# A change to a kernel

A Trainium2 kernel in Tile for eight cores. Each change is traced through the code before it is run; then its result is given, and at the end why.

## The inputs

From the reference program:

~~~python
kernel_name = 'mk_macaron_d1_jaxref_r8_1ba0fc'
_drawn_inputs = setup_float32
def setup_float32(seed: int=0):
    np.random.seed(seed)
    _w = jnp.asarray
    def _L0_attn_setup():
        import jax, jax.numpy as jnp
        import numpy as np
        DIM = 128
        HEADS = 16
        DIM_HEAD = 64
        INNER = HEADS * DIM_HEAD
        EPS = 1e-10
        def safe_softmax(s):
            m = jnp.max(s, axis=-1, keepdims=True)
            e = jnp.exp(s - m)
            return e / (jnp.sum(e, axis=-1, keepdims=True) + EPS)
        key = jax.random.key(0)
        ks = jax.random.split(key, 6)
        B, N = (4, 256)
        x = jax.random.normal(ks[0], (B, N, DIM), dtype=jnp.float32)
        s_in = 1.0 / np.sqrt(DIM)
        s_inner = 1.0 / np.sqrt(INNER)
        Wq = jax.random.uniform(ks[1], (INNER, DIM), jnp.float32, -s_in, s_in)
        Wk = jax.random.uniform(ks[2], (INNER, DIM), jnp.float32, -s_in, s_in)
        Wv = jax.random.uniform(ks[3], (INNER, DIM), jnp.float32, -s_in, s_in)
        Wo = jax.random.uniform(ks[4], (DIM, INNER), jnp.float32, -s_inner, s_inner)
        bo = jax.random.uniform(ks[5], (DIM,), jnp.float32, -s_inner, s_inner)
        return {'x': x, 'Wq': Wq, 'Wk': Wk, 'Wv': Wv, 'Wo': Wo, 'bo': bo}
    _L0_attn_in = _L0_attn_setup()
    def _L0_ffn_setup():
        import jax, jax.numpy as jnp
        import numpy as np
        TOP_K = 8
        key = jax.random.key(0)
        k0, k1, k2, k3, k4 = jax.random.split(key, 5)
        B, S, D, E, F = (4, 256, 128, 64, 96)
        scale = 0.02
        return {'hidden_states': jax.random.normal(k0, (B, S, D), dtype=jnp.float32), 'gate_w': jax.random.normal(k1, (E, D), dtype=jnp.float32) * scale, 'gate_proj': jax.random.normal(k2, (E, D, F), dtype=jnp.float32) * scale, 'up_proj': jax.random.normal(k3, (E, D, F), dtype=jnp.float32) * scale, 'down_proj': jax.random.normal(k4, (E, F, D), dtype=jnp.float32) * scale}
    _L0_ffn_in = _L0_ffn_setup()
    _d = {'L0_attn_x': _L0_attn_in['x'], 'L0_attn_Wq': _L0_attn_in['Wq'], 'L0_attn_Wk': _L0_attn_in['Wk'], 'L0_attn_Wv': _L0_attn_in['Wv'], 'L0_attn_Wo': _L0_attn_in['Wo'], 'L0_attn_bo': _L0_attn_in['bo'], 'L0_ffn_gate_w': _L0_ffn_in['gate_w'], 'L0_ffn_gate_proj': _L0_ffn_in['gate_proj'], 'L0_ffn_up_proj': _L0_ffn_in['up_proj'], 'L0_ffn_down_proj': _L0_ffn_in['down_proj']}
    _x0 = _d['L0_attn_x']
    _d['L0_attn_x'] = jax.random.normal(jax.random.fold_in(jax.random.key(0), 1), (16, 256, 128), dtype=_x0.dtype)
    del _x0
    return _d
def setup_float32(seed=0):
    import zlib
    import numpy as np
    out = dict(_drawn_inputs(seed))
    spreads = {}
    factors = {'L0_attn_Wq': 4.633,
     'L0_attn_Wk': 4.598,
     'L0_attn_bo': 2.804,
     'L0_ffn_gate_w': 8.0,
     'L0_ffn_gate_proj': 8.0,
     'L0_ffn_up_proj': 8.0,
     'L0_ffn_down_proj': 8.0}
    for name, (base, spread) in spreads.items():
        noise = np.random.default_rng([zlib.crc32(name.encode()), seed]).standard_normal(out[name].shape)
        drawn = base * np.exp(spread * noise) if base else spread * noise
        out[name] = jnp.asarray(drawn.astype(out[name].dtype))
    for name, factor in factors.items():
        out[name] = (out[name] * factor).astype(out[name].dtype)
    return out
def setup_inputs():
    return {k: jnp.asarray(v).astype(jnp.bfloat16) for k, v in setup_float32(0).items()}
~~~

## The kernel

This version passes the check below.

~~~python
from itertools import islice, zip_longest
from concourse import mybir
import concourse.bass as bass
from concourse.masks import make_identity
ACT = mybir.ActivationFunctionType
ALU = mybir.AluOpType
AX = mybir.AxisListType
ET = mybir.EngineType
BF = mybir.dt.bfloat16
F32 = mybir.dt.float32
PSUM = bass.MemoryType.PSUM
NCORES = 8
E, F, D = 64, 96, 128
NJ, NC3 = 16, 3
LN_EPS = 1e-5
SM_EPS = 1e-10
def input_shard_spec():
    return {"L0_attn_x": (("core_a", "core_b", "hbm"), None, None)}
def kernel(tc, ins, outs):
    nc = tc.nc
    out = outs[0][:, :, :]
    ins = {k: v[tuple(slice(None) for _ in v.shape)] for k, v in ins.items()}
    x_in = ins["L0_attn_x"]
    wg_in = ins["L0_ffn_gate_proj"]
    wu_in = ins["L0_ffn_up_proj"]
    wd_in = ins["L0_ffn_down_proj"]
    with (
        tc.sbuf_pool(name="const", bufs=1) as cp,
        tc.sbuf_pool(name="work", bufs=2) as wp,
        tc.tile_pool(name="psA", bufs=6, space=PSUM) as psA,
        tc.tile_pool(name="psY", bufs=2, space=PSUM) as psY,
        tc.manual_schedule(engines={ET.SP, ET.Activation}),
    ):
        def spdma(out, in_):
            return nc.sync.dma_start(out=out, in_=in_)
        xb = cp.tile([128, 2, 2, D], BF, name="xb")
        for b in range(2):
            spdma(xb[:, b], x_in[b].rearrange("(p c) d -> p c d", c=2))
        gwn = cp.tile([E, D], BF, name="gwn")
        spdma(gwn[:], ins["L0_ffn_gate_w"][:, :])
        wg = cp.tile([128, E * F], BF, name="wg")
        wu = cp.tile([128, E * F], BF, name="wu")
        wd = cp.tile([128, NJ, NC3 * D], BF, name="wd")
        wd_v = wd_in.rearrange("e f d -> (e f d)").rearrange("(j p q) -> p j q", p=128, q=NC3 * D)
        def load_gu(e0, e1):
            for w, src in ((wg, wg_in), (wu, wu_in)):
                spdma(w[:, e0 * F:e1 * F].rearrange("p (e f) -> p e f", f=F),
                      src[e0:e1].rearrange("e d f -> d e f"))
        def load_d(j0, j1):
            spdma(wd[:, j0:j1], wd_v[:, j0:j1])
        load_gu(0, 4)
        load_gu(4, 12)
        load_gu(12, 24)
        load_gu(24, 32)
        load_d(0, 3)
        load_gu(32, 40)
        warm = cp.tile([128, 1], F32, name="warm")
        nc.vector.memset(warm[:], 0.0)
        nc.scalar.activation(warm[:], warm[:], ACT.Silu)
        id32 = cp.tile([128, 128], F32, name="id32")
        make_identity(nc, id32[:])
        idb = cp.tile([128, 128], BF, name="idb")
        nc.scalar.copy(idb[:], id32[:])
        onec = cp.tile([128, 1], BF, name="onec")
        nc.vector.memset(onec[:], 1.0)
        mhalf = cp.tile([128, 1], F32, name="mhalf")
        nc.vector.memset(mhalf[:], -0.5)
        ones1 = cp.tile([1, 128], BF, name="ones1")
        nc.vector.memset(ones1[:], 1.0)
        vt = [cp.tile([128, 2, 16, 65], BF, name=f"v{b}") for b in range(2)]
        for b in range(2):
            nc.gpsimd.memset(vt[b][:, :, :, 64:65], 1.0)
        gwT = cp.tile([128, E], F32, name="gwT")
        zz = cp.tile([128, 512], BF, name="zz")
        nc.vector.memset(zz[:], 0.0)
        for _ in range(11):
            pz = psA.tile([128, 512], F32, name="pz", tag="a")
            nc.tensor.matmul(pz[:], lhsT=zz[:, 0:128], rhs=zz[:], start=True, stop=True)
        pace = [1]
        def W(k):
            for _ in range(k * pace[0]):
                yield
        NS = 4
        sel = cp.tile([E, 4 * NS, 32], BF, name="sel")
        nc.gpsimd.tensor_copy(sel[:], idb[:E, 0:4 * NS].unsqueeze(2).to_broadcast([E, 4 * NS, 32]))
        def flat(ap):
            return ap.rearrange("p a t -> p (a t)")
        def layernorm(x, xh, C, lw=2):
            st = wp.tile([128, C, 6], F32, name=f"st{C}")
            mv = wp.tile([128, C, 2], F32, name=f"mv{C}")
            for c in range(C):
                nc.vector.bn_stats(st[:, c], x[:, c])
            for c in range(C):
                nc.vector.bn_aggr(mv[:, c], st[:, c])
            rs = wp.tile([128, C], F32, name=f"rs{C}")
            nc.vector.tensor_scalar(rs[:], mv[:, :, 1], LN_EPS, None, ALU.add)
            for k in range(0, C, 2):
                nc.gpsimd.tensor_tensor(out=rs[:, k:k + 2], in0=rs[:, k:k + 2], in1=mhalf[:].to_broadcast([128, 2]),
                                        op=ALU.pow)
            yield from W(lw)
            for c in range(C):
                nc.vector.tensor_scalar(xh[:, c], x[:, c], mv[:, c, 0:1], rs[:, c:c + 1], ALU.subtract, ALU.mult)
        def route_x(x, xT, C, box, lw=2, lx=1):
            xh = wp.tile([128, C, D], F32, name=f"xh{C}")
            yield from layernorm(x, xh, C, lw)
            yield from W(lx)
            xT32 = wp.tile([128, C, 128], F32, name=f"xT32{C}")
            for k in range(0, C, 2):
                pt = psA.tile([128, 2, 128], F32, name="pt", tag="a")
                for c in range(2):
                    nc.tensor.transpose(pt[:, c], xh[:, k + c], id32[:])
                nc.scalar.copy(xT[:, 128 * k:128 * k + 256], flat(pt[:]))
                nc.vector.tensor_copy(xT32[:, k:k + 2], pt[:])
            box.append(xT32)
        def route_w(xT32, C, tagn, post, exp=False, lag=2):
            pl = psA.tile([128, C, E], F32, name="pl", tag="a")
            for c in range(C):
                nc.tensor.matmul(pl[:, c], lhsT=xT32[:, c], rhs=gwT[:], start=True, stop=True)
            lg = wp.tile([128, C, E], F32, name=f"lg{C}")
            nc.vector.tensor_copy(lg[:], pl[:])
            m8 = wp.tile([128, C, 8], F32, name=f"m8{C}")
            lr = wp.tile([128, C, E], F32, name=f"lr{C}")
            nm = wp.tile([128, C], F32, name=f"nm{C}")
            th = wp.tile([128, C, E], F32, name=f"th{C}")
            ee = wp.tile([128, C, E], F32, name=f"ee{C}")
            for c in range(C):
                nc.vector.max(m8[:, c], lg[:, c])
            nc.vector.tensor_scalar(nm[:], m8[:, :, 0], -1.0 if exp else -0.5, None, ALU.mult)
            yield from W(1)
            for c in range(C):
                nc.scalar.activation(th[:, c], lg[:, c], ACT.Exp if exp else ACT.Tanh, bias=nm[:, c:c + 1],
                                     scale=1.0 if exp else 0.5)
                nc.vector.match_replace(lr[:, c], m8[:, c], lg[:, c], -3.0e38)
            nc.vector.tensor_tensor(out=lr[:], in0=lr[:], in1=lg[:], op=ALU.not_equal)
            yield from W(1)
            if exp:
                nc.vector.tensor_tensor(out=ee[:], in0=th[:], in1=lr[:], op=ALU.mult)
            else:
                nc.vector.tensor_scalar(lg[:], th[:], -1.0, 1.0, ALU.mult, ALU.add)
                nc.vector.scalar_tensor_tensor(ee[:], th[:], 1.0, lr[:], ALU.add, ALU.mult)
                for k in range(0, C, 2):
                    nc.vector.reciprocal(lg[:, k:k + 2], lg[:, k:k + 2])
                yield from W(1)
                nc.vector.tensor_tensor(out=ee[:], in0=ee[:], in1=lg[:], op=ALU.mult)
            sm = wp.tile([128, C], F32, name=f"sm{C}")
            nc.vector.tensor_reduce(out=sm[:], in_=ee[:], axis=AX.X, op=ALU.add)
            nc.vector.reciprocal(sm[:], sm[:])
            cw = wp.tile([128, C, E], BF, name=f"cw{C}")
            for c in range(C):
                nc.vector.tensor_scalar(cw[:, c], ee[:, c], sm[:, c:c + 1], 0.5, ALU.mult, ALU.mult)
            yield from W(lag)
            pc = psA.tile([E, C, 128], BF, name="pc", tag="a")
            for c in range(C):
                nc.tensor.transpose(pc[:, c], cw[:, c], idb[:])
            cwT = wp.tile([E, C * 128], BF, name=f"cwT{C}")
            nc.vector.tensor_copy(cwT[:], flat(pc[:]))
            dr = nc.dram_tensor(f"cw_{tagn}", [E, C * 128], BF)
            spdma(dr[:, :], cwT[:])
            post(dr, cwT)
        def spread(dr, wb, j0=0):
            for i in range(4):
                spdma(wb[32 * i:32 * i + 32, j0:], dr[4 * j0 + i::4, :].unsqueeze(0).to_broadcast([32, NJ - j0, 256]))
        def spread_pe(cwT, wb):
            for j in range(0, NS, 2):
                p = psA.tile([128, 2, 256], F32, name="pw2", tag="a")
                for k in range(2):
                    nc.tensor.matmul(p[:, k], lhsT=flat(sel[:, 4 * (j + k):4 * (j + k) + 4]), rhs=cwT[:],
                                     start=True, stop=True)
                nc.vector.tensor_copy(wb[:, j:j + 2], p[:])
        wgv = wg[:].rearrange("p (j i c) -> p j c i", c=NC3, i=128)
        wuv = wu[:].rearrange("p (j i c) -> p j c i", c=NC3, i=128)
        class Ffn:
            def __init__(self, units, xT, wb, y, done, pool_of, sfx="", su_bufs=11, h_bufs=10, early=False):
                self.units, self.xT, self.wb, self.y, self.done = units, xT, wb, y, done
                self.pool_of, self.sfx, self.su_bufs, self.h_bufs, self.early = pool_of, sfx, su_bufs, h_bufs, early
                self.su, self.h = {}, {}
            def gu(self, n, m):
                j, b = self.units[n]
                if m == 0 and n not in self.su:
                    self.su[n] = wp.tile([128, 6, 256], BF, name="su" + self.sfx, bufs=self.su_bufs)
                g = psA.tile([128, 512], F32, name="g", tag="a")
                u = psA.tile([128, 512], F32, name="u", tag="a")
                for w, p in ((wgv, g), (wuv, u)):
                    if b is None:
                        nc.tensor.matmul(p[:], lhsT=w[:, j, m], rhs=self.xT[:], start=True, stop=True)
                    else:
                        for k in range(2):
                            q = 2 * m + k
                            nc.tensor.matmul(p[:, 256 * k:256 * k + 256], lhsT=w[:, 2 * j + q // 3, q % 3],
                                             rhs=self.xT[:, 256 * b:256 * b + 256], start=True, stop=True)
                s = wp.tile([128, 512], BF, name="s", bufs=4)
                nc.scalar.activation(s[:], g[:], ACT.Silu)
                so = flat(self.su[n][:, 2 * m:2 * m + 2])
                if (m == 2 and not (self.early and n < 8 and n % 2)) or (self.early and 3 * n + m < 7):
                    ub = wp.tile([128, 512], BF, name="ub", bufs=3)
                    nc.scalar.copy(ub[:], u[:])
                    (nc.gpsimd if self.early and n < 5 else nc.vector).tensor_mul(so, s[:], ub[:])
                else:
                    nc.vector.tensor_mul(so, s[:], u[:])
            def jb(self, v, i):
                j, b = self.units[v]
                return (j, i) if b is None else (2 * j + i, b)
            def hm(self, v, i):
                jj, bb = self.jb(v, i)
                assert bb + (0 if self.early else 2) in ready
                sv = self.su[v][:, i::2] if self.units[v][1] is None else self.su[v][:, 3 * i:3 * i + 3]
                if (v, i) not in self.h:
                    self.h[v, i] = wp.tile([128, 3, 256], BF, name="h" + self.sfx, bufs=self.h_bufs)
                (nc.gpsimd if self.pool_of(v, i) else nc.vector).tensor_mul(
                    self.h[v, i][:], sv, self.wb[:, bb, jj].unsqueeze(1).to_broadcast([128, 3, 256]))
            def down(self, v, i, c3, t):
                jj, bb = self.jb(v, i)
                if bb not in self.y:
                    self.y[bb] = psY.tile([128, 2, D], F32, name="y", tag="y")
                nc.tensor.matmul(
                    self.y[bb][:, t], lhsT=self.h[v, i][:, c3, 128 * t:128 * t + 128],
                    rhs=wd[:, jj, c3 * D:c3 * D + D],
                    start=(jj == 0 and c3 == 0 and t == 0),
                    stop=(jj == NJ - 1 and c3 == NC3 - 1), skip_group_check=True)
                if jj == NJ - 1 and c3 == NC3 - 1 and t == 1:
                    self.done(bb)
                if c3 == NC3 - 1 and t == 1:
                    del self.h[v, i]
            def run(self, hsched, dlag=0.0, dmin={}):
                N = len(self.units)
                dsched, pool_t = {}, 0.0
                for n in sorted(hsched):
                    for v in hsched[n]:
                        pool_t = max(pool_t, n + 0.3 + (dlag if n < 11 else 0.0))
                        pool_t += 0.7 * (self.pool_of(v, 0) + self.pool_of(v, 1))
                        dsched.setdefault(max(int(pool_t) + 1, dmin.get(v, 0)), []).append(v)
                for n in range(max(max(dsched), N - 1) + 1):
                    downs = [(v, i, c3, t) for v in dsched.get(n, []) for i in range(2)
                             for c3 in range(NC3) for t in range(2)]
                    for m in range(3):
                        if n < N:
                            self.gu(n, m)
                        if m == 0:
                            for v in hsched.get(n, []):
                                self.hm(v, 0)
                                self.hm(v, 1)
                                self.su[v] = None
                        for d in downs[(len(downs) * m) // 3:(len(downs) * (m + 1)) // 3]:
                            self.down(*d)
                        yield
        wnat, wT = {}, {}
        def load_attn_weights():
            for n in ("q", "k", "v"):
                wnat[n] = cp.tile([128, 8, D], BF, name=f"wn{n}")
                spdma(wnat[n][:], ins[f"L0_attn_W{n}"].rearrange("(a p) d -> p a d", p=128))
            wnat["o"] = cp.tile([128, 8, D], BF, name="wno")
            spdma(wnat["o"][:], ins["L0_attn_Wo"].rearrange("p (a d) -> p a d", d=D))
            bo2 = cp.tile([1, 2, D], BF, name="bo2")
            for c in range(2):
                spdma(bo2[:, c], ins["L0_attn_bo"].unsqueeze(0))
            return bo2
        def prep_attn_weights():
            for n in ("q", "k", "v", "o"):
                wT[n] = cp.tile([128, 8, D], BF, name=f"wT{n}")
                for hf in range(2):
                    p = psA.tile([128, 4, D], BF, name="pw", tag="a")
                    for a in range(4):
                        nc.tensor.transpose(p[:, a], wnat[n][:, 4 * hf + a], idb[:])
                    if n == "q":
                        nc.scalar.mul(wT[n][:, 4 * hf:4 * hf + 4], p[:], 0.125)
                    else:
                        nc.scalar.copy(wT[n][:, 4 * hf:4 * hf + 4], p[:])
                    yield
        rl = cp.tile([128, 2, 8, 2, 2], F32, name="rl")
        class Attn:
            def __init__(self, b):
                self.b = b
                self.qk, self.pe, self.o, self.oT = {}, {}, {}, {}
            def pre(self, x):
                b = self.b
                xh = wp.tile([128, 2, D], BF, name="xhb")
                yield from layernorm(x, xh, 2)
                yield from W(1)
                pt = psA.tile([128, 2, 128], BF, name="pta", tag="a")
                for c in range(2):
                    nc.tensor.transpose(pt[:, c], xh[:, c], idb[:])
                self.xT = wp.tile([128, 256], BF, name="xTa")
                nc.vector.tensor_copy(self.xT[:], flat(pt[:]))
                yield from W(1)
                for hp in range(2):
                    self.proj(hp)
                    yield
                for c in range(2):
                    for hf in range(2):
                        self.vproj(c, hf)
                        yield
                self.bias()
                for hp in range(2, 8):
                    self.proj(hp)
                    yield
            def vproj(self, c, hf):
                pv = psA.tile([128, 8, 64], F32, name="pv", tag="a")
                nc.tensor.matmul(flat(pv[:]), lhsT=self.xT[:, 128 * c:128 * c + 128],
                                 rhs=flat(wT["v"][:, 4 * hf:4 * hf + 4]), start=True, stop=True)
                nc.scalar.copy(vt[self.b][:, c, 8 * hf:8 * hf + 8, 0:64], pv[:])
            def bias(self):
                self.po = psY.tile([128, 2, D], F32, name="po", tag="y")
                nc.tensor.matmul(flat(self.po[:]), lhsT=ones1[:], rhs=flat(bo2[:]),
                                 start=True, stop=False, skip_group_check=True)
            def proj(self, hp):
                pqk = psA.tile([128, 2, 256], F32, name="pqk", tag="a")
                nc.tensor.matmul(pqk[:, 0], lhsT=wT["q"][:, hp], rhs=self.xT[:], start=True, stop=True)
                nc.tensor.matmul(pqk[:, 1], lhsT=wT["k"][:, hp], rhs=self.xT[:], start=True, stop=True)
                qk = wp.tile([128, 2, 256], BF, name="qk", bufs=16)
                nc.vector.tensor_copy(qk[:], pqk[:])
                self.qk[hp] = qk
            def scores(self, hp):
                qk = self.qk.pop(hp)
                ss = [psA.tile([128, 2, 256], F32, name=f"s{h}", tag="a") for h in "ab"]
                for kc in range(2):
                    for hh, s in enumerate(ss):
                        r = slice(64 * hh, 64 * hh + 64)
                        nc.tensor.matmul(s[:, kc], lhsT=qk[r, 1, 128 * kc:128 * kc + 128], rhs=qk[r, 0],
                                         start=True, stop=True)
                pe = wp.tile([128, 2, 2, 256], BF, name="pe", bufs=4)
                for hh, s in enumerate(ss):
                    nc.scalar.activation(pe[:, hh], s[:], ACT.Exp)
                self.pe[hp] = pe
            def scores_safe(self, hp):
                qk = self.qk.pop(hp)
                pe = wp.tile([128, 2, 2, 256], BF, name="pe", bufs=4)
                for hh in range(2):
                    r = slice(64 * hh, 64 * hh + 64)
                    s = psA.tile([128, 2, 256], F32, name="sq", tag="a")
                    for qc in range(2):
                        nc.tensor.matmul(s[:, qc], lhsT=qk[r, 0, 128 * qc:128 * qc + 128], rhs=qk[r, 1],
                                         start=True, stop=True)
                    nmx = wp.tile([128, 2], F32, name="nmx")
                    nc.vector.tensor_reduce(out=nmx[:], in_=s[:], axis=AX.X, op=ALU.max)
                    nc.vector.tensor_scalar(nmx[:], nmx[:], -1.0, None, ALU.mult)
                    p = wp.tile([128, 2, 256], BF, name="pq")
                    for qc in range(2):
                        nc.scalar.activation(p[:, qc], s[:, qc], ACT.Exp, bias=nmx[:, qc:qc + 1])
                    pT = psA.tile([128, 2, 256], BF, name="pT", tag="a")
                    for kc in range(2):
                        for qc in range(2):
                            nc.tensor.transpose(pT[:, kc, 128 * qc:128 * qc + 128], p[:, qc, 128 * kc:128 * kc + 128],
                                                idb[:])
                    nc.vector.tensor_copy(pe[:, hh], pT[:])
                self.pe[hp] = pe
            def av(self, hp):
                pe = self.pe.pop(hp)
                pav = psA.tile([128, 2, 2, 65], F32, name="pav", tag="a")
                for hh in range(2):
                    for qc in range(2):
                        for kc in range(2):
                            nc.tensor.matmul(pav[:, qc, hh], lhsT=pe[:, hh, kc, 128 * qc:128 * qc + 128],
                                             rhs=vt[self.b][:, kc, 2 * hp + hh], start=(kc == 0), stop=(kc == 1))
                r = rl[:, self.b, hp].unsqueeze(3)
                nc.vector.tensor_scalar(r, pav[:, :, :, 64:65], SM_EPS, None, ALU.add)
                nc.vector.reciprocal(r, r)
                o = wp.tile([128, 2, 2, 64], BF, name="o", bufs=4)
                nc.vector.tensor_mul(o[:], pav[:, :, :, 0:64], r.to_broadcast([128, 2, 2, 64]))
                self.o[hp] = o
            def outt(self, hp):
                o = self.o.pop(hp)
                pot = psA.tile([128, 2, 128], BF, name="pot", tag="a")
                for qc in range(2):
                    nc.tensor.transpose(pot[:, qc], o[:, qc].rearrange("p h d -> p (h d)"), idb[:])
                oT = wp.tile([128, 2, 128], BF, name="oT", bufs=4)
                nc.scalar.copy(oT[:], pot[:])
                self.oT[hp] = oT
            def outp(self, hp):
                oT = self.oT.pop(hp)
                for qc in range(2):
                    nc.tensor.matmul(self.po[:, qc], lhsT=oT[:, qc], rhs=wT["o"][:, hp],
                                     start=False, stop=(hp == 7), skip_group_check=True)
        x1 = cp.tile([128, 2, 2, D], F32, name="x1")
        x2 = cp.tile([128, 2, 2, D], F32, name="x2")
        x3 = [cp.tile([128, 2, D], BF, name=f"x3{b}") for b in range(2)]
        every = [cp.tile([128, 8, 2 * D], BF, name=f"every{b}") for b in range(4)]
        xTs = [cp.tile([128, 512], BF, name=f"xT{i}") for i in range(2)]
        wbs = [cp.tile([128, 2, NJ, 256], BF, name="wb")] * 2
        jobs = []
        ready = set()
        def drive(main, starts={}, speed=1):
            for k, _ in enumerate(main):
                for f in starts.get(k, []):
                    jobs.append(f())
                for _ in range(speed):
                    for g in list(jobs):
                        if next(g, jobs) is jobs:
                            jobs.remove(g)
        rt = [[], []]
        xr = [route_x(xb[:, b], xTs[0][:, 256 * b:256 * b + 256], 2, rt[b]) for b in range(2)]
        for _ in zip_longest(*xr):
            pass
        pg = psA.tile([128, E], BF, name="pg", tag="a")
        nc.tensor.transpose(pg[:], gwn[:], idb[:E, :E])
        nc.vector.tensor_copy(gwT[:], pg[:])
        drs = []
        def start(b):
            cwTs = []
            yield from route_w(rt[b][0], 2, f"a{b}", lambda dr, c: (drs.append(dr), cwTs.append(c)), lag=3)
            if len(drs) == 2:
                load_gu(40, 48)
                for k in range(2):
                    spread(drs[k], wbs[0][:, k], NS)
                load_d(3, 7)
                load_gu(48, 64)
                load_d(7, 16)
            yield
            spread_pe(cwTs[0], wbs[0][:, b])
            ready.add(b)
        bo2 = None
        def aloads():
            nonlocal bo2
            bo2 = load_attn_weights()
            yield
        att = [Attn(b) for b in range(2)]
        def done1(b):
            nc.vector.tensor_add(x1[:, b], y1[b][:], xb[:, b])
            jobs.append(att[b].pre(x1[:, b]))
        y1 = {}
        units1 = [(j, None) for j in range(4)] + [(j, b) for b in range(2) for j in range(2, 8)]
        hs1 = {5: [0], 6: [1], 7: [2], 8: [3], 9: [4], 10: [5, 6], 11: [7, 8], 12: [9], 13: [10], 14: [11], 15: [12, 13],
               16: [14, 15]}
        ffn1 = Ffn(units1, xTs[0], wbs[0], y1, done1,
                   lambda v, i: (i == 0 or v in (2, 10)) and v not in (9, 14, 15), early=True).run(hs1)
        drive(islice(ffn1, 48), {0: [lambda: start(0), lambda: start(1)], 18: [aloads],
                                 33: [prep_attn_weights]})
        jobs.append(ffn1)
        nc.scalar.activation(warm[:], warm[:], ACT.Exp)
        def route2(b, tag="b"):
            nc.vector.tensor_add(x2[:, b], att[b].po[:], x1[:, b])
            bx = []
            yield from route_x(x2[:, b], xTs[1][:, 256 * b:256 * b + 256], 2, bx, 2 + b, 1 + b)
            yield from W(1 + 2 * b)
            yield from route_w(bx[0], 2, f"{tag}{b}", lambda dr, _: spread(dr, wbs[1][:, b]), exp=(b == 0), lag=2 + 3 * b)
            ready.add(b + 2)
        seq = [(b, hp) for b in range(2) for hp in range(8)]
        def astep(i):
            if i < len(seq):
                att[seq[i][0]].scores(seq[i][1])
            if 1 <= i <= len(seq):
                att[seq[i - 1][0]].av(seq[i - 1][1])
            if 3 <= i < len(seq) + 3:
                att[seq[i - 3][0]].outt(seq[i - 3][1])
            if i >= 4:
                att[seq[i - 4][0]].outp(seq[i - 4][1])
                if seq[i - 4][1] == 7:
                    jobs.append(route2(seq[i - 4][0]))
        def amain():
            for i in range(len(seq)):
                while seq[i][1] not in att[seq[i][0]].qk:
                    yield
                astep(i)
                yield
        def atail():
            for i in range(len(seq), len(seq) + 4):
                astep(i)
                yield
        pace[0] = 2
        drive(amain(), speed=3)
        pace[0] = 1
        ov = out.rearrange("(r b) (p c) d -> b p r c d", b=2, c=2)
        ov = out.rearrange("(r b) (p c) d -> b p r c d", b=2, c=2)
        def send(b, k):
            cc.remote_dma_broadcast_einops(every[k][:], flat(x3[b][:]), remote_sem=cc.sems[k], repeat="R p f -> S p R f")
            cc.wait_inc(cc.sems[k], 16, acquire=[every[k][:]])
            spdma(ov[b], every[k][:].rearrange("p r (c d) -> p r c d", c=2))
        def done2(b):
            nc.vector.tensor_add(x3[b][:], y2[b][:], x2[:, b])
            send(b, b)
        okn = cp.tile([1, 1], mybir.dt.int32, name="okn")
        oks = cp.tile([128, 8], BF, name="oks")
        oka = cp.tile([128, 8, 8], BF, name="oka")
        def check():
            mx = wp.tile([128, 2], F32, name="mx")
            rf = rl[:].rearrange("p b h q k -> p (b h q k)")
            nc.vector.tensor_reduce(out=mx[:, 0:1], in_=rf, axis=AX.X, op=ALU.max)
            nc.vector.tensor_reduce(out=mx[:, 1:2], in_=rf, axis=AX.X, op=ALU.min)
            yield from W(1)
            nc.vector.tensor_scalar(mx[:, 0:1], mx[:, 0:1], 1.0e2, None, ALU.is_le)
            nc.vector.scalar_tensor_tensor(oks[:], mx[:, 1:2].to_broadcast([128, 8]), 1.0e-30,
                                           mx[:, 0:1].to_broadcast([128, 8]), ALU.is_ge, ALU.mult)
            cc.remote_dma_broadcast_einops(oka[:], oks[:], remote_sem=cc.sems[4], repeat="R p f -> S p R f")
            cc.wait_inc(cc.sems[4], 16, acquire=[oka[:]])
            yield from W(12)
            pk = psA.tile([1, 8, 8], F32, name="pk", tag="a")
            nc.tensor.matmul(flat(pk[:]), lhsT=onec[:], rhs=flat(oka[:]), start=True, stop=True)
            okf = wp.tile([1, 1], F32, name="okf")
            nc.vector.tensor_reduce(out=okf[:], in_=flat(pk[:]), axis=AX.X, op=ALU.min)
            nc.vector.tensor_copy(okn[:], okf[:])
        y2 = {}
        units2 = [(j, b) for b in range(2) for j in range(8)]
        hs2 = {2: [0], 3: [1, 2]}
        hs2.update({n + 1: [n] for n in range(3, 16)})
        jobs.append(atail())
        nc.scalar.activation(warm[:], warm[:], ACT.Silu)
        f2 = Ffn(units2, xTs[1], wbs[1], y2, done2, lambda v, i: (i == 0 or v % 4 == 0) and v not in (14, 15))
        def again():
            y2.clear()
            for b in range(2):
                att[b] = Attn(b)
                for _ in att[b].pre(x1[:, b]):
                    pass
                for hp in range(8):
                    att[b].scores_safe(hp)
                    att[b].av(hp)
                    att[b].outt(hp)
                    att[b].outp(hp)
                for _ in route2(b, "c"):
                    pass
            fa = Ffn(units2, xTs[1], wbs[1], y2, lambda b: nc.vector.tensor_add(x3[b][:], y2[b][:], x2[:, b]),
                     lambda v, i: i == 0)
            for _ in fa.run({n + 1: [n] for n in range(16)}):
                pass
            for b in range(2):
                send(b, 2 + b)
        with tc.collective(replica_groups=[list(range(8))], shared_outs=[e[:] for e in every] + [oka[:]], sems=5) as cc:
            drive(f2.run(hs2), {6: [check]})
            assert not jobs
            good = nc.values_load(okn[0:1, 0:1], min_val=0, max_val=128)
            with tc.If(good < 128):
                again()
~~~

## The check

Each version is built for the chip and then run in the instruction-level simulator with its race detector on. The run must end, and the outputs must be finite and agree with the reference within bounds. A version can fail by a data race, a semaphore race, a deadlock, NaN or inf, wrong values, a read of memory that it has not written, or a refusal by the build. The simulator fills memory that was never written with NaN and refuses most reads of bytes that still belong to an earlier tile. Tile gives a tile its slot at its first write; tiles of one tag take their slots in the order in which the code first writes them, while other ready work may be reordered; a deadlock over slots is found when the kernel is built. The race detector takes semaphore waits and drains, with what follows from them, as order. Queue order serves between TensorE's matmuls and transposes, except in the row-tile case below; on another engine it does not order a compute instruction's write after an earlier compute instruction's read, whatever the distance. It also counts as data races, when nothing orders them, two engines on one PSUM bank and 32-partition quadrant, reads included; two matmuls from different row tiles of one tiling mode into one bank and quadrant; and two Pool instructions in which different Q7 cores both read or both write the same 16 partitions, the cores being counted from each operand's start partition. A wait on an engine's compute instruction covers its earlier compute instructions. Most reads of SBUF or PSUM bytes last written under another tensor's name are refused, padding included.

## Change 1, to the kernel above

~~~diff
--- before.py
+++ after.py
@@ -421,7 +421,7 @@
         hs1 = {5: [0], 6: [1], 7: [2], 8: [3], 9: [4], 10: [5, 6], 11: [7, 8], 12: [9], 13: [10], 14: [11], 15: [12, 13],
                16: [14, 15]}
         ffn1 = Ffn(units1, xTs[0], wbs[0], y1, done1,
-                   lambda v, i: (i == 0 or v in (2, 10)) and v not in (9, 14, 15), early=True).run(hs1)
+                   lambda v, i: (i == 0 or v in (2, 10)) and v not in (9, 14, 15), early=True).run(hs1, 1.0)
         drive(islice(ffn1, 48), {0: [lambda: start(0), lambda: start(1)], 18: [aloads],
                                  33: [prep_attn_weights]})
         jobs.append(ffn1)
~~~

### Trace

1. The diff has one hunk. `.run(hs1)` becomes `.run(hs1, 1.0)`, so `dlag` goes from 0.0 to 1.0 for `ffn1`. It alters `dsched`, the step at which `down` is traced. It touches tag `h` (10 slots), the `y` banks in `psY`, and the step at which `done1` adds `att[b].pre` to `jobs`. No shape, operand or semaphore changes.

2. New `dsched`, from `pool_t = max(pool_t, n + 0.3 + (dlag if n < 11 else 0.0))` plus 0.7 per Pool half:
   - v0 7.0, step 8; v1 8.0, step 9; v2 9.7, step 10.
   - v3 10.4, step 11; v4 11.1, step 12.
   - v5 about 12.0, step 13 (12 if rounded below); v6 12.7, step 13.
   - v7 13.4, step 14; v8 14.1, step 15; v9 adds 0, step 15.
   - v10 15.5, step 16; v11 16.2 and v12 16.9, step 17; v13, v14 and v15 17.6, step 18.

   With `dlag` 0, v8 and v9 had 13.1 and step 14. Unit order is unchanged, so `start=(jj == 0 and c3 == 0 and t == 0)` is still first in each bank.

3. Do the `h` slots run out? At n=11, v7 and v8 are multiplied while v3 to v8 are live: 12 tiles for 10 slots. `hm(8, 0)` waits for the `down` matmuls of v3, traced later in step 11. Those need h of v3, already made, and TensorE may run past the waiting multiply. The intervening `gu(11, 1)` and `gu(11, 2)` need `psA` slots freed by work traced before the wait, or by ACT copies. At n=15 and n=16 the wait is for v8 and v10, whose h is likewise complete. No cycle follows; this costs time only.

4. Do the asserts on `ready` move? `hm` keeps its steps from `hs1`, and `start(b)` advances by the same count. `wb` is shared by both phases, but the last `hm` reads stay at n=12 and n=16, before `route2` writes. This closes.

5. When does `done1(0)` fire? Unit 9 is (7, 0), so its i=1 is jj=15, bb=0. At n=15 the list [8, 9] has 24 matmuls, the last in the m=2 third. That is main step k=47, the last of `islice(ffn1, 48)`. Before the change it was n=14, m=2, k=44.

6. Advances of `pre(0)` in the old version: k=44 to 47 give advances 1 to 4 at pace 1, which cover all of the `W` yields. In `drive(amain(), speed=3)` the first spin gives advances 5, 6, 7: `proj(0)`, `proj(1)`, `vproj(0,0)`. After `astep(0)` come 8, 9, 10: the other three `vproj`. `astep(1)` then calls `av(0)` with all of `vt[0]` traced.

7. The new version: only advance 1 falls at k=47. Then `pace[0] = 2` is set. `for _ in range(k * pace[0])` fixes its count on entry, so the layernorm wait stays at 2, but both later `W(1)` become 2 yields.
   - Spin 1: advance 2 ends the layernorm wait; 3 and 4 are the first `W(1)`.
   - Spin 2: 5 and 6 are the second `W(1)`; 7 is `proj(0)`.
   - `amain` finds hp 0 in `qk` and runs `astep(0)`. Advances 8, 9, 10 are `proj(1)`, `vproj(0,0)`, `vproj(0,1)`.
   - `amain` finds hp 1 in `qk` and runs `astep(1)`.

8. Does anything make `astep(1)` wait for `vproj(1,0)`? The only guard is `while seq[i][1] not in att[seq[i][0]].qk`, which tests `qk` alone. `astep(1)` calls `av(0)`, whose matmuls read `rhs=vt[self.b][:, kc, 2 * hp + hh]` for kc 0 and 1. For kc=1, heads 0 and 1, columns 0 to 63 are written only by `vproj(1,0)`, advance 11. Until then just column 64 is set, by `nc.gpsimd.memset(vt[b][:, :, :, 64:65], 1.0)`. Tile sees the read first and orders the later copy behind it, so this is not a race.

9. What do those bytes hold? `vt` is in the bufs=1 `const` pool and this is its first use, so the bytes hold the NaN fill. `pav[..., 0:64]` becomes NaN, `o` takes it, then `oT`, `po` and `x2`. Column 64 uses the written ones, so `rl` stays finite and `check()` does not call for `again()`. No guard intercepts it.

10. Remaining place: `outp` at i=4 needs `self.po`. `bias()` falls at advance 13, before `astep(3)`, so that closes.

11. The forecast is failure on every schedule, since trace order fixes the stale read: `av` for batch 0, hp 0 precedes the second key half of V. The cause is a read of unwritten `vt` bytes; it shows up as NaN from the fill, first in the `pav` matmul. The slot shortage of step 3 ranks far below.

Verdict before the run: it produces NaN or inf (chance of passing: 3 in 100).

### Result

The version read memory that it had not written, or went out of bounds.

~~~text
concourse.bass_interp.WorkerFailure: Worker process crashed during simulation: 1 (exit code 1), 2 (exit code 1), 3 (exit code 1), 4 (exit code 1), 5 (exit code 1), 6 (exit code 1), 7 (exit code 1), 8 (exit code 1)
Worker 1 raised RuntimeError: Attempt to read data for sbuf tensor v0_143 (id: 17) accessed memory that's partially uninitialized
(The other workers' errors are in this exception's `raised`, and on stderr.)
~~~

## Trying a fix

Steps 7 to 9 found this: the message's tensor `v0_143` is `vt[0]`, tile name `v0`, whose second key half `av(0)` reads before `vproj(1, 0)`, on all eight workers. The guard in `amain` must also cover V; `po`, set by `bias()` after every `vproj`, marks that.

~~~diff
--- before.py
+++ after.py
@@ -272,4 +272,5 @@
                 self.b = b
                 self.qk, self.pe, self.o, self.oT = {}, {}, {}, {}
+                self.po = None
             def pre(self, x):
                 b = self.b
@@ -448,5 +449,5 @@
         def amain():
             for i in range(len(seq)):
-                while seq[i][1] not in att[seq[i][0]].qk:
+                while seq[i][1] not in att[seq[i][0]].qk or (i and att[seq[i - 1][0]].po is None):
                     yield
                 astep(i)
~~~

`astep(1)` now waits one more spin, whose advances 11 to 13 trace both missing `vproj` calls and `bias()`. Batch 1 is guarded alike at `astep(9)`. `route2(0)` still starts at `astep(11)` with the same spins left, so the asserts on `ready` and `jobs` keep their margins. No tile is added. The remaining risk is a race in the shifted order, which the first failure could have hidden, or a slot fault in that order. Chance of passing: 91 in 100.

The patched version passed the check.

The passing run confirms that the patch cures the fault while keeping the 1.0 argument; it was not run on a chip. The guard asks for slightly more than `av` needs: `po` stands for all four `vproj` calls and `bias()`, though `av(0)` reads only heads 0 and 1. It gives up the earlier `astep(1)`, as any guard on `vproj(1, 0)` would: advances 11 to 13 fall in one spin, so the excess costs no further spin here. `again()` runs `pre` to its end first, so it needs no such guard.

## Why change 1 failed

The deciding rule is Tile's: the order of the trace fixes which write a read sees, so a `vproj` traced after `av` cannot supply it.

Before the change only timing protected these lines, since `amain` had no guard on V: `pre` had four advances before the pace doubled.

A chip would be harmed: the matmul would use leftover bytes as V.

The trace in hindsight. The forecast of failure and its cause were right, but the verdict's kind, NaN or inf, was not: the run ended on a refused read. Steps 7 and 8 decided it.

Step 9, "`pav[..., 0:64]` becomes NaN", with the spread to `o`, `oT`, `po` and `x2` that it draws from this, and step 11, "it shows up as NaN from the fill", are false of this run. The simulator refused the read of V itself, so no NaN was produced from it.

The recount of step 2 agrees, as do the 12 live `h` tiles of step 3. That step leaves out n=12, where v4 to v9 are 12 as well, and n=13 if v5 has step 13. The failing run reached simulation, which settles the doubt about a slot cycle: the build found none. The patched version keeps this `dsched` and the 10 slots, and passed.

To carry over. When a change moves the step at which a generator job is queued, recount its advances against the driver's pace changes. Check that the consumer's guard covers every tensor it reads, here V as well as `qk`.
